# A change to a kernel

A Trainium2 kernel in raw Bass. Each change is traced through the code before it is run; then its result is given, and at the end why.

## The inputs

The reference program's inputs, by name, type and shape:

~~~text
x: float32 [3125, 64]
src: int32 [103125]
dst: int32 [103125]
edge_attr_64: float32 [103125, 64]
L0_gnn_enc_node_w: float32 [64, 64]
L0_gnn_enc_node_b: float32 [64]
L0_gnn_enc_edge_w: float32 [64, 64]
L0_gnn_enc_edge_b: float32 [64]
L0_gnn_ln_g: float32 [4, 64]
L0_gnn_ln_b: float32 [4, 64]
L0_gnn_mlp1_w: float32 [4, 64, 128]
L0_gnn_mlp1_b: float32 [4, 128]
L0_gnn_mlp_ln_g: float32 [4, 128]
L0_gnn_mlp_ln_b: float32 [4, 128]
L0_gnn_mlp2_w: float32 [4, 128, 64]
L0_gnn_mlp2_b: float32 [4, 64]
L0_gnn_t: float32 [4]
~~~

## The kernel

This version passes the check below. Parts that the changes do not touch are left out, as marked.

~~~python
import concourse.bass as bass
from concourse import mybir
from contextlib import ExitStack
P = 128
F = 64
HID = 128
LAYERS = 4
NODES = 3125
EDGES = 103125
NT = -(-NODES // P)
NP_ROWS = NT * P
HALVES = 2
CH = 1024
KT = CH // P
BANK = 512
SLOTS = 3
XS = 2
PB = 4
EA = -(-EDGES // HALVES)
EB = EDGES - EA
COLS = -(-EA // BANK) * BANK
NCH = -(-COLS // CH)
ROWS = P // HALVES
RC = COLS // ROWS
SKIP = (COLS - EA) // P
CHUNK_ROWS = P * HALVES * KT
BOUNDARY_ROW = NCH * CHUNK_ROWS
ZERO_ROW = BOUNDARY_ROW + 1
TABLE_ROWS = BOUNDARY_ROW + 2
EPS_MSG = 1e-7
LN_EPS = 1e-5
BIG = 1.5e38
FAR = 1 << 20
GROUPS = [(0, 4), (4, 4), (8, 4), (12, 4), (16, 4), (20, 3), (23, 2)]
NG = len(GROUPS)
TG = 4
H0_GROUPS = [(0, 7), (7, 7), (14, 7), (21, 4)]
KEEP_PIECES = [(0, 4), (4, 20), (20, 64)]
KEY_SLOTS = 3
assert ROWS * RC == COLS and sum(n for _, n in GROUPS) == NT and sum(n for _, n in H0_GROUPS) == NT
def width(c):
    return min(CH, COLS - c * CH)
def tiles(c):
    return width(c) // P
def pieces(c):
    return 2 * (width(c) // BANK)
def first_tile(c):
    return SKIP if c == 0 else 0
PIECES_BEFORE = [0]
for _c in range(NCH):
    PIECES_BEFORE.append(PIECES_BEFORE[-1] + pieces(_c))
GATHERS_BEFORE = [[0] for _ in range(SLOTS)]
for _c in range(NCH):
    GATHERS_BEFORE[_c % SLOTS].append(GATHERS_BEFORE[_c % SLOTS][-1] + HALVES * (tiles(_c) - first_tile(_c)))
assert NCH % SLOTS == 0
def gnn_kernel(nc, x_nodes, x_t, dst_stream, src_tiles, attr_t, enc_node_w, enc_node_b, enc_edge_w, enc_edge_b,
               ln_g, ln_b, mlp1, mlp_ln_g, mlp_ln_b, mlp2_w, mlp2_b, t_in,
               z_table, rows_table, keep_dram, keys_dram, out):
    f32, i32, u8 = mybir.dt.float32, mybir.dt.int32, mybir.dt.uint8
    ALU, ACT, AX = mybir.AluOpType, mybir.ActivationFunctionType, mybir.AxisListType
    dst_now = [dst_stream[h, 1:1 + COLS].rearrange("(r c) -> r c", c=RC) for h in range(HALVES)]
    dst_before = [dst_stream[h, 0:COLS].rearrange("(r c) -> r c", c=RC) for h in range(HALVES)]
    z_rows = z_table.rearrange("(t p) f -> p t f", p=P)
    rows_by_chunk = rows_table[0:BOUNDARY_ROW, :].rearrange("(c p h k) e -> c p h (k e)", c=NCH, p=P, h=HALVES)
    with ExitStack() as ctx:
        def sb(name, shape, dt=f32):
            return ctx.enter_context(nc.sbuf_tensor(name, shape, dt))
        def slots(name, n, shape, dt=f32):
            return [sb(f"{name}{s}", shape, dt) for s in range(n)]
        def sem(name):
            return ctx.enter_context(nc.semaphore(name))
        def sems(name, n):
            return [sem(f"{name}{s}") for s in range(n)]
        ident = sb("ident", [P, P])
# ... lines 75 to 98 left out
        carry = slots("carry", SLOTS, [P, 2])
        state_all = sb("state_all", [P, 2, 2, CH])
        state = [state_all[:, s] for s in range(2)]
        rows_all = sb("rows_all", [P, 2, HALVES, KT, 2, F])
        rows = [rows_all[:, s] for s in range(2)]
        below = state_all[:, :, :, :].rearrange("p a b c -> p (a b c)")[:, 0:NT * P].rearrange("p (t r) -> p t r", r=P)
        xT = rows_all[:, :, :, :, :, :].rearrange("p s h k q f -> p (s h k q f)")[0:F + 1, 0:NP_ROWS]
        ends = sb("ends", [1, 3 * P])
        ends_max = sb("ends_max", [1, F])
        ends_shift = sb("ends_shift", [1, P])
        ends_exp = sb("ends_exp", [1, P])
        ends_w = sb("ends_w", [1, 2, P])
        ends_row = sb("ends_row", [1, 2, F])
        zero_row = sb("zero_row", [1, 2 * F])
        x_sb = sb("x_sb", [P, NT, F])
        z_sb = sb("z_sb", [P, NT, F])
        h_sb = sb("h_sb", [P, NT, F])
        agg = sb("agg", [P, NT, 2 * F])
        na = slots("na", 2, [P, TG, F])
        nb = slots("nb", 2, [P, TG, F])
# ... lines 119 to 127 left out
        var1, sd1, rstd1 = (slots(n, 2, [P, TG]) for n in ("var1", "sd1", "rstd1"))
        var2, sd2, rstd2 = (slots(n, 2, [P, TG]) for n in ("var2", "sd2", "rstd2"))
        var3, sd3, rstd3, mean3 = (slots(n, 2, [P, TG]) for n in ("var3", "sd3", "rstd3", "mean3"))
        agg_flat = agg[:, :, :].rearrange("p t e -> p (t e)")
        keys = agg_flat[:, 0:RC]
        key_rows = [agg_flat[:, (1 + i) % KEY_SLOTS * RC:((1 + i) % KEY_SLOTS + 1) * RC] for i in range(KEY_SLOTS)]
        dnow = msg[0][:, 0:RC].bitcast(i32)
# ... lines 135 to 144 left out
        at_end = sb("at_end", [P, NT])
# ... lines 146 to 151 left out
        cnt_eq = sb("cnt_eq", [P, NT])
        in_b = sb("in_b", [P, NT])
        pos_f = sb("pos_f", [P, NT])
        col_i = sb("col_i", [P, NT], i32)
        chunk_i = sb("chunk_i", [P, NT], i32)
        tile_i = sb("tile_i", [P, NT], i32)
        lane_i = sb("lane_i", [P, NT], i32)
        chunk_f = sb("chunk_f", [P, NT])
        tile_f = sb("tile_f", [P, NT])
        lane_f = sb("lane_f", [P, NT])
        pos_i = sb("pos_i", [P, NT], i32)
        X = [ctx.enter_context(nc.psum_tensor(f"X{s}", [P, CH], f32)) for s in range(XS)]
        pt = [ctx.enter_context(nc.psum_tensor(f"pt{s}", [P, BANK], f32)) for s in range(PB)]
        in_bank = [X[0][:, s * BANK:(s + 1) * BANK] for s in range(2)]
        hid_bank = [X[1][:, s * BANK:(s + 1) * BANK] for s in range(2)]
        turn_bank = [pt[0], pt[1]]
        conv_bank = [pt[2], pt[3]]
        h0_bank = [in_bank[0], in_bank[1], hid_bank[0], hid_bank[1]]
        settled = sem("settled")
        x_landed, dst_landed, consts_landed, consts_set = sem("x_landed"), sem("dst_landed"), sem("consts_landed"), sem("consts_set")
# ... lines 172 to 180 left out
        attr_landed, gathered, stored = sems("attr_landed", SLOTS), sems("gathered", SLOTS), sems("stored", 2)
        x_ready, msg_ready, tm_ready, pen_ready = sem("x_ready"), sem("msg_ready"), sem("tm_ready"), sem("pen_ready")
        run_max, seg_max, seg_copied, shifted = sem("run_max"), sem("seg_max"), sem("seg_copied"), sem("shifted")
        exp_ready, dropped, drop_exp, carry_ready = sem("exp_ready"), sem("dropped"), sem("drop_exp"), sem("carry_ready")
        weighted, den_ready, num_ready = sem("weighted"), sem("den_ready"), sem("num_ready")
        turned, rows_ready = sem("turned"), sem("rows_ready")
        ends_t, ends_shifted, ends_exped, ends_step = sem("ends_t"), sem("ends_shifted"), sem("ends_exped"), sem("ends_step")
        ends_ready, ends_stored = sem("ends_ready"), sem("ends_stored")
        agg_gathered = sems("agg_gathered", NG)
# ... lines 190 to 197 left out
        N_X, N_DST, N_CONST, N_PARAM = 3, 6, 3, 7
        PREP_CHUNKS = range(1, 1 + NT)
        @block.sync
        def _(sp):
# ... lines 202 to 213 left out
            def load_attr(g):
                if g >= SLOTS:
                    sp.wait_ge(x_ready, g - SLOTS + 1)
                c = g % NCH
                sp.dma_start(attr[g % SLOTS][:, 0:width(c)], attr_t[c * P:(c + 1) * P, 0:width(c)])\
                    .then_inc(attr_landed[g % SLOTS], 16)
# ... lines 220 to 245 left out
            sp.wait_ge(consts_set, 4)
            sp.dma_start(rows_table[ZERO_ROW:ZERO_ROW + 1, :], zero_row[:, :]).then_inc(zero_stored, 16)
            loaded = 3
            for layer in range(LAYERS):
                for c in range(NCH):
                    g = layer * NCH + c
                    while loaded <= min(g + SLOTS + 2, (layer + 1) * NCH + SLOTS - 1, LAYERS * NCH - 1):
                        load_attr(loaded)
                        loaded += 1
                    sp.wait_ge(rows_ready, layer * PIECES_BEFORE[NCH] + PIECES_BEFORE[c + 1])
                    if tiles(c) == KT or layer == 0:
                        sp.dma_start(rows_by_chunk[c], rows[g % 2].rearrange("p h k q f -> p h (k q f)"))\
                            .then_inc(stored[g % 2], 16)
                    else:
                        sp.dma_start(rows_by_chunk[c][:, :, 0:tiles(c) * 2 * F],
                                     rows[g % 2][:, :, 0:tiles(c)].rearrange("p h k q f -> p h (k q f)"))\
                            .then_inc(stored[g % 2], 16)
                    if c == NCH - 1:
                        sp.wait_ge(ends_ready, layer + 1)
                        sp.dma_start(rows_table[BOUNDARY_ROW:BOUNDARY_ROW + 1, :],
                                     ends_row[:, :, :].rearrange("o q f -> o (q f)")).then_inc(ends_stored, 16)
                if layer < LAYERS - 1:
                    for i, (t, n) in enumerate(GROUPS):
                        sp.wait_ge(z_ready, layer * NG + i + 1)
# ... lines 270 to 280 left out
        def _(pool):
            nc.gpsimd.memset(ident[:, :], 0.0).then_inc(ident_set, 1)
            pool.wait_ge(ident_set, 1)
            nc.gpsimd.affine_select(out=ident[:, :], in_=ident[:, :], compare_op=ALU.not_equal, fill=1.0, base=0,
                                    pattern=[[-1, P]], channel_multiplier=1).then_inc(ident_set, 1)
# ... lines 286 to 289 left out
            def settle():
                pool.sem_inc(settled, 1)
            def gather_keys(i):
                if i == 0:
                    pool.wait_ge(rows_found, 1)
                    pool.wait_ge(keys_stored, 16)
                if i >= KEY_SLOTS:
                    pool.wait_ge(keys_counted, i - KEY_SLOTS + 1)
                settle()
                pool.indirect_dma_start(out=key_rows[i % KEY_SLOTS], out_offset=None, in_=keys_dram,
                                        in_offset=bass.IndirectOffsetOnAxis(ap=row_i[:, i:i + 1], axis=0))\
                    .then_inc(keys_gathered[i % KEY_SLOTS], 16)
            for layer in range(LAYERS):
                if layer == 0:
                    pool.wait_ge(idx_landed, 16)
                    pool.wait_ge(z_stored, 16 * len(H0_GROUPS))
                else:
                    pool.wait_ge(z_stored, 16 * (len(H0_GROUPS) + layer * NG))
                for c in range(NCH):
                    g = layer * NCH + c
                    s = g % SLOTS
                    if g >= SLOTS:
                        pool.wait_ge(x_ready, g - SLOTS + 1)
                    settle()
                    for n in range(first_tile(c) * HALVES, tiles(c) * HALVES):
# ... lines 315 to 317 left out
                            .then_inc(gathered[s], 16)
                    if layer == 0 and c in PREP_CHUNKS:
                        gather_keys(c - PREP_CHUNKS[0])
                pool.wait_ge(stored[0], 16 * ((layer + 1) * NCH // 2 + ((layer + 1) * NCH) % 2))
                pool.wait_ge(stored[1], 16 * ((layer + 1) * NCH // 2))
                pool.wait_ge(ends_stored, 16 * (layer + 1))
                if layer == 0:
                    pool.wait_ge(zero_stored, 16)
                    pool.wait_ge(pos_ready, 1)
                settle()
                for i, (t0, n) in enumerate(GROUPS):
# ... lines 329 to 333 left out
        def _(pe):
            pe.wait_ge(x_landed, 16 * N_X)
            pe.wait_ge(consts_set, 3)
            for i, (t0, n) in enumerate(H0_GROUPS):
                for t in range(t0, t0 + n):
# ... lines 339 to 343 left out
            pe.wait_ge(consts_landed, 16 * N_CONST)
            pe.wait_ge(pool_set, 2)
            pe.wait_ge(h0_copied, len(H0_GROUPS))
            def edge_sum(layer, c):
                g = layer * NCH + c
                s = g % SLOTS
                pe.wait_ge(attr_landed[s], 16 * (g // SLOTS + 1))
                x = X[g % XS]
                if g >= XS:
                    pe.wait_ge(num_ready, g - XS + 1)
                for b in range(0, width(c), BANK):
                    nc.tensor.matmul(x[:, b:b + BANK], enc_edge2[:, :], attr[s][:, b:b + BANK], start=True, stop=False)
                pe.wait_ge(gathered[s], 16 * (layer * GATHERS_BEFORE[s][-1] + GATHERS_BEFORE[s][c // SLOTS + 1]))
                for k in range(tiles(c)):
                    last = nc.tensor.matmul(x[:, k * P:(k + 1) * P], gath[s][:, k * P:(k + 1) * P], ident[:, :],
                                            is_transpose=True, start=False, stop=((k + 1) * P % BANK == 0))
                last.then_inc(x_ready, 1)
            def turn_states(layer, c):
                g = layer * NCH + c
                done = layer * PIECES_BEFORE[NCH] + PIECES_BEFORE[c]
                for q in range(2):
                    if q == 0:
                        pe.wait_ge(den_ready, g + 1)
                    else:
                        pe.wait_ge(num_ready, g + 1)
                    for b in range(0, width(c), BANK):
                        bank = pt[done % PB]
                        if done >= PB:
                            pe.wait_ge(rows_ready, done - PB + 1)
                        for k in range(BANK // P):
                            last = nc.tensor.transpose(bank[:, k * P:(k + 1) * P],
                                                       state[g % 2][:, q, b + k * P:b + (k + 1) * P], ident[:, :])
                        last.then_inc(turned, 1)
                        done += 1
            def turn_in(q, i, n):
                pe.wait_ge(in_ready, q + 1)
                for k in range(n):
                    last = nc.tensor.transpose(in_bank[q % 2][0:F, k * P:(k + 1) * P], node_in[q % 2][:, k, :], ident[:, :])
                last.then_inc(in_t, 1)
            def hidden(q, i, n, layer):
                pe.wait_ge(in_copied, q + 1)
                for k in range(n):
                    last = nc.tensor.matmul(hid_bank[q % 2][:, k * HID:(k + 1) * HID], inT[q % 2][:, k * P:(k + 1) * P],
                                            w1[:, layer, :], start=True, stop=True)
                last.then_inc(hidden_ready, 1)
            def turn_hid(q, i, n):
                pe.wait_ge(hid_ready, q + 1)
                for k in range(n):
                    last = nc.tensor.transpose(turn_bank[q % 2][:, k * P:(k + 1) * P], hid[q % 2][:, k, :], ident[:, :])
                last.then_inc(hid_t, 1)
            def convolve(q, i, n, layer):
                pe.wait_ge(hid_copied, q + 1)
                for k in range(n):
                    last = nc.tensor.matmul(conv_bank[q % 2][:, k * F:(k + 1) * F], hidT[q % 2][:, k * P:(k + 1) * P],
                                            w2[:, layer, :], start=True, stop=True)
                last.then_inc(conv_ready, 1)
            for layer in range(LAYERS):
                if layer > 0:
                    pe.wait_ge(h_added, layer * NG)
                edge_sum(layer, 0)
                for c in range(1, NCH):
                    edge_sum(layer, c)
                    turn_states(layer, c - 1)
                turn_states(layer, NCH - 1)
                g = layer * NCH + NCH - 1
                w = width(NCH - 1)
                last_col = [seg[g % SLOTS][:, 1:2], state[g % 2][:, 0, w - 1:w], state[g % 2][:, 1, w - 1:w]]
                for n, col in enumerate(last_col):
                    last = nc.tensor.matmul(in_bank[1][0:1, n * P:(n + 1) * P], col, ident[:, :], start=True, stop=True)
                last.then_inc(ends_t, 1)
                if layer == 0:
                    pe.wait_ge(weights_ready, 1)
                for i in range(NG + 1):
                    q = layer * NG + i
# ... lines 418 to 426 left out
        def _(act):
            def penalties(layer, c):
                g = layer * NCH + c
                s = g % SLOTS
                w = width(c)
                if layer == 0:
                    for i, (a, b) in enumerate(KEEP_PIECES):
                        if a * RC <= c * CH + w:
                            act.wait_ge(keep_landed[i], 16 * HALVES)
                if g >= SLOTS:
                    act.wait_ge(seg_max, g - SLOTS + 1)
                nc.scalar.activation(pen[s][:, 0:w + 1], keep8[:, c * CH:c * CH + w + 1], ACT.Copy,
                                     scale=BIG, bias=-BIG).then_inc(pen_ready, 1)
            def messages(layer, c):
                g = layer * NCH + c
                s = g % SLOTS
                w = width(c)
                act.wait_ge(x_ready, g + 1)
                if g >= SLOTS:
                    act.wait_ge(weighted, g - SLOTS + 1)
                nc.scalar.activation(msg[s][:, 0:w], X[g % XS][:, 0:w], ACT.Relu, bias=edge_bias[:, :]).then_inc(msg_ready, 1)
                act.wait_ge(msg_ready, g + 1)
                nc.scalar.activation(X[g % XS][:, 0:w], msg[s][:, 0:w], ACT.Copy, scale=tcol[:, layer:layer + 1])\
                    .then_inc(tm_ready, 1)
            def exponents(layer, c):
                g = layer * NCH + c
                s = g % SLOTS
                w = width(c)
                before = width((c - 1) % NCH)
                act.wait_ge(seg_copied, g + 1)
                nc.scalar.activation(drop[s][:, 0:1], seg[(g - 1) % SLOTS][:, 1:2], ACT.Relu, bias=seg[s][:, 0:1], scale=-1.0)\
                    .then_inc(dropped, 1)
                act.wait_ge(dropped, g + 1)
                nc.scalar.activation(drop[s][:, 1:2], drop[s][:, 0:1], ACT.Exp, scale=-1.0).then_inc(drop_exp, 1)
                act.wait_ge(drop_exp, g + 1)
                if g > 0:
                    act.wait_ge(num_ready, g)
                nc.scalar.activation(carry[s][:, :], state[(g - 1) % 2][:, :, before - 1], ACT.Copy, scale=drop[s][:, 1:2])\
                    .then_inc(carry_ready, 1)
                act.wait_ge(shifted, g + 1)
                nc.scalar.activation(X[g % XS][:, 0:w], X[g % XS][:, 0:w], ACT.Exp).then_inc(exp_ready, 1)
            def copy_rows(layer, c):
                g = layer * NCH + c
                done = layer * PIECES_BEFORE[NCH] + PIECES_BEFORE[c]
                k = BANK // P
                if g >= 2:
                    act.wait_ge(stored[g % 2], 16 * (g // 2))
                for part in range(2):
                    for b in range(width(c) // BANK):
                        act.wait_ge(turned, done + 1)
                        nc.scalar.activation(rows[g % 2][:, :, b * k:(b + 1) * k, part, :].rearrange("p h k f -> p k h f"),
                                             pt[done % PB][:, :].rearrange("p (k h f) -> p k h f", k=k, h=HALVES),
                                             ACT.Copy).then_inc(rows_ready, 1)
                        done += 1
            def denominators(layer, i):
                t, n = GROUPS[i]
                act.wait_ge(agg_gathered[i], 16 * n * (layer + 1))
                nc.scalar.activation(nb[(layer * NG + i) % 2][:, 0:n, :], agg[:, t:t + n, 0:F], ACT.Copy, bias=1e-16)\
                    .then_inc(nb_ready, 1)
            def copy_in(q, n):
                act.wait_ge(in_t, q + 1)
                nc.scalar.activation(inT[q % 2][0:F, 0:n * P], in_bank[q % 2][0:F, 0:n * P], ACT.Copy).then_inc(in_copied, 1)
            def square_hidden(q, n):
                act.wait_ge(hidden_ready, q + 1)
                nc.scalar.activation(sq1[q % 2][:, 0:n, :], hid_bank[q % 2][:, 0:n * HID].rearrange("p (k e) -> p k e", k=n),
                                     ACT.Square).then_inc(hidden_sq, 1)
            def deviation(count, ready, var, sd, n, scale, done):
                act.wait_ge(ready, count)
                nc.scalar.activation(sd[:, 0:n], var[:, 0:n], ACT.Sqrt, bias=eps_col[:, :], scale=scale).then_inc(done, 1)
            def copy_hid(q, n, layer):
                act.wait_ge(hid_t, q + 1)
                nc.scalar.activation(hidT[q % 2][:, 0:n * P], turn_bank[q % 2][:, 0:n * P], ACT.Relu,
                                     bias=b1c[:, layer:layer + 1], scale=g1c[:, layer:layer + 1]).then_inc(hid_copied, 1)
            def square_h(q, t, n):
                act.wait_ge(h_added, q + 1)
                nc.scalar.activation(sq2[q % 2][:, 0:n, :], h_sb[:, t:t + n, :], ACT.Square).then_inc(h_sq, 1)
            def write_z(q, t, n):
                act.wait_ge(zn_ready, q + 1)
                nc.scalar.activation(z_sb[:, t:t + n, :], zn[q % 2][:, 0:n, :], ACT.Relu).then_inc(z_ready, 1)
            def square_y(i, n):
                act.wait_ge(y_ready, i + 1)
                nc.scalar.activation(sq3[i % 2][:, 0:n, :], yn[i % 2][:, 0:n, :], ACT.Square).then_inc(y_sq, 1)
            for i, (t, n) in enumerate(H0_GROUPS):
                act.wait_ge(h0_ready, i + 1)
                nc.scalar.activation(z_sb[:, t:t + n, :], h0_bank[i][:, 0:n * F].rearrange("p (t f) -> p t f", f=F), ACT.Copy)\
                    .then_inc(h0_copied, 1)
            act.wait_ge(consts_landed, 16 * N_CONST)
            act.wait_ge(consts_set, 5)
            for layer in range(LAYERS):
                for c in range(NCH):
                    if c == 0:
                        penalties(layer, 0)
                        if layer == 0:
                            act.wait_ge(t_landed, 16)
                    messages(layer, c)
                    if c >= 2:
                        copy_rows(layer, c - 2)
                    exponents(layer, c)
                    if c < NCH - 1:
                        penalties(layer, c + 1)
                copy_rows(layer, NCH - 2)
                copy_rows(layer, NCH - 1)
                act.wait_ge(ends_shifted, layer + 1)
                nc.scalar.activation(ends_exp[:, :], ends_shift[:, :], ACT.Exp).then_inc(ends_exped, 1)
                if layer == 0:
                    act.wait_ge(params_landed, 16 * N_PARAM)
                denominators(layer, 0)
                for i in range(NG + 3):
# ... lines 535 to 556 left out
        def _(dve):
            v = nc.vector
            class Steps:
                def __init__(self, s):
                    self.s, self.n = s, 0
                def mark(self, ins):
                    self.n += 1
                    ins.then_inc(self.s, 1)
                def wait(self):
                    dve.wait_ge(self.s, self.n)
                def link(self, ins):
                    self.mark(ins)
                    self.wait()
# ... lines 570 to 605 left out
            p.link(v.tensor_scalar(row_f[:, :], row_f[:, :], float(ROWS - 1), None, ALU.add))
            v.tensor_copy(row_i[:, :], row_f[:, :]).then_inc(rows_found, 1)
            p.link(v.memset(state[1][:, :, width(NCH - 1) - 1:width(NCH - 1)], 0.0))
            def softmax_sums(layer, c):
                g = layer * NCH + c
                s = g % SLOTS
                w = width(c)
                x = X[g % XS][:, 0:w]
                dve.wait_ge(tm_ready, g + 1)
                dve.wait_ge(pen_ready, g + 1)
                if g > 0:
                    dve.wait_ge(seg_copied, g)
                v.tensor_tensor_scan(out=x, data0=pen[s][:, 0:w], data1=x, initial=seg[(g - 1) % SLOTS][:, 1:2],
                                     op0=ALU.add, op1=ALU.max).then_inc(run_max, 1)
                dve.wait_ge(run_max, g + 1)
                v.tensor_tensor_scan(out=x[:, ::-1], data0=pen[s][:, 1:w + 1][:, ::-1], data1=x[:, ::-1],
                                     initial=-BIG, op0=ALU.add, op1=ALU.max).then_inc(seg_max, 1)
                dve.wait_ge(seg_max, g + 1)
                v.tensor_copy(seg[s][:, :], X[g % XS][:, 0:w:w - 1]).then_inc(seg_copied, 1)
                dve.wait_ge(seg_copied, g + 1)
                v.scalar_tensor_tensor(out=x, in0=msg[s][:, 0:w], scalar=tcol[:, layer:layer + 1], in1=x,
                                       op0=ALU.mult, op1=ALU.subtract).then_inc(shifted, 1)
                keep = keep8[:, c * CH:c * CH + w]
                dve.wait_ge(exp_ready, g + 1)
                dve.wait_ge(carry_ready, g + 1)
                if g >= 2:
                    dve.wait_ge(turned, layer * PIECES_BEFORE[NCH] + PIECES_BEFORE[c - 1] if c >= 1 else
                                layer * PIECES_BEFORE[NCH] - pieces(NCH - 1))
                v.tensor_tensor_scan(out=state[g % 2][:, 0, 0:w], data0=keep, data1=x, initial=carry[s][:, 0:1],
                                     op0=ALU.mult, op1=ALU.add).then_inc(den_ready, 1)
                dve.wait_ge(den_ready, g + 1)
                v.tensor_tensor(x, x, msg[s][:, 0:w], ALU.mult).then_inc(weighted, 1)
                dve.wait_ge(weighted, g + 1)
                v.tensor_tensor_scan(out=state[g % 2][:, 1, 0:w], data0=keep, data1=x, initial=carry[s][:, 1:2],
                                     op0=ALU.mult, op1=ALU.add).then_inc(num_ready, 1)
            def count_keys(i):
                dve.wait_ge(keys_gathered[i % KEY_SLOTS], 16 * (i // KEY_SLOTS + 1))
# ... lines 643 to 649 left out
            def find_positions():
# ... lines 651 to 655 left out
                p.link(v.tensor_tensor(pos_f[:, :], pos_f[:, :], cnt_le[:, :], ALU.add))
                p.link(v.scalar_tensor_tensor(out=pos_f[:, :], in0=in_b[:, :], scalar=float(-COLS), in1=pos_f[:, :],
                                              op0=ALU.mult, op1=ALU.add))
                p.link(v.tensor_copy(col_i[:, :], pos_f[:, :]))
                p.mark(v.tensor_single_scalar(chunk_i[:, :], col_i[:, :], CH.bit_length() - 1, ALU.arith_shift_right))
                p.mark(v.tensor_single_scalar(tile_i[:, :], col_i[:, :], CH - P, ALU.bitwise_and))
                p.link(v.tensor_single_scalar(lane_i[:, :], col_i[:, :], P - 1, ALU.bitwise_and))
                p.mark(v.tensor_copy(chunk_f[:, :], chunk_i[:, :]))
                p.mark(v.tensor_copy(tile_f[:, :], tile_i[:, :]))
                p.link(v.tensor_copy(lane_f[:, :], lane_i[:, :]))
                p.mark(v.tensor_scalar(tile_f[:, :], tile_f[:, :], 1.0 / P, None, ALU.mult))
                p.link(v.tensor_scalar(pos_f[:, :], chunk_f[:, :], float(CHUNK_ROWS), None, ALU.mult))
                p.link(v.scalar_tensor_tensor(out=pos_f[:, :], in0=lane_f[:, :], scalar=float(HALVES * KT), in1=pos_f[:, :],
                                              op0=ALU.mult, op1=ALU.add))
                p.link(v.scalar_tensor_tensor(out=pos_f[:, :], in0=in_b[:, :], scalar=float(KT), in1=pos_f[:, :],
                                              op0=ALU.mult, op1=ALU.add))
                p.link(v.tensor_tensor(pos_f[:, :], pos_f[:, :], tile_f[:, :], ALU.add))
                p.link(v.tensor_scalar(lane_f[:, :], pos_f[:, :], -1.0, float(BOUNDARY_ROW), ALU.mult, ALU.add))
                p.link(v.tensor_tensor(lane_f[:, :], lane_f[:, :], at_end[:, :], ALU.mult))
                p.link(v.tensor_tensor(pos_f[:, :], pos_f[:, :], lane_f[:, :], ALU.add))
                p.link(v.tensor_scalar(pos_f[:, :], pos_f[:, :], float(-ZERO_ROW), None, ALU.add))
                p.link(v.tensor_tensor(pos_f[:, :], pos_f[:, :], cnt_eq[:, :], ALU.mult))
                p.link(v.tensor_scalar(pos_f[:, :], pos_f[:, :], float(ZERO_ROW), None, ALU.add))
                v.tensor_copy(pos_i[:, :], pos_f[:, :]).then_inc(pos_ready, 1)
            def centre_weights():
                dve.wait_ge(params_landed, 16 * N_PARAM)
# ... lines 682 to 697 left out
            def merge_ends(layer):
                e = ns
                dve.wait_ge(ends_t, layer + 1)
                e.link(v.tensor_copy(ends[:, :], in_bank[1][0:1, 0:3 * P]))
                e.link(v.tensor_scalar(ends[:, F:P], ends[:, F:P], pen_same[0:1, :], None, ALU.add))
                e.link(v.tensor_tensor(ends_max[:, :], ends[:, 0:F], ends[:, F:P], ALU.max))
                e.mark(v.tensor_tensor(ends_shift[:, 0:F], ends[:, 0:F], ends_max[:, :], ALU.subtract))
                v.tensor_tensor(ends_shift[:, F:P], ends[:, F:P], ends_max[:, :], ALU.subtract).then_inc(ends_shifted, 1)
                dve.wait_ge(ends_exped, layer + 1)
                e.mark(v.tensor_tensor(ends_w[:, 0, :], ends[:, P:2 * P], ends_exp[:, :], ALU.mult))
                e.link(v.tensor_tensor(ends_w[:, 1, :], ends[:, 2 * P:3 * P], ends_exp[:, :], ALU.mult))
                v.tensor_tensor(ends_row[:, :, :], ends_w[:, :, 0:F], ends_w[:, :, F:P], ALU.add).then_inc(ends_ready, 1)
            def numerators(layer, i):
                t, n = GROUPS[i]
                s = (layer * NG + i) % 2
                dve.wait_ge(agg_gathered[i], 16 * n * (layer + 1))
                ns.mark(v.scalar_tensor_tensor(out=na[s][:, 0:n, :], in0=agg[:, t:t + n, 0:F], scalar=EPS_MSG,
                                               in1=agg[:, t:t + n, F:2 * F], op0=ALU.mult, op1=ALU.add))
            def root(count, ready, sd, rstd, n):
                dve.wait_ge(ready, count)
                ns.link(v.reciprocal(rstd[:, 0:n], sd[:, 0:n]))
            def scaled(dst, src, rstd, n, size):
                return v.tensor_tensor(dst, src, rstd[:, 0:n].unsqueeze(2).broadcast_to([P, n, size]), ALU.mult)
# ... lines 721 to 783 left out
            for layer in range(LAYERS):
# ... lines 785 to 793 left out
                        dve.wait_ge(h_added, layer * NG)
                        ns.link(v.tensor_tensor(h_sb[:, :, :], h_sb[:, :, :], b2[:, layer:layer + 1, :].broadcast_to([P, NT, F]),
                                                ALU.add))
                merge_ends(layer)
                nodes(layer)
def kernel(x, src, dst, edge_attr_64, L0_gnn_enc_node_w, L0_gnn_enc_node_b, L0_gnn_enc_edge_w, L0_gnn_enc_edge_b,
           L0_gnn_ln_g, L0_gnn_ln_b, L0_gnn_mlp1_w, L0_gnn_mlp1_b, L0_gnn_mlp_ln_g, L0_gnn_mlp_ln_b, L0_gnn_mlp2_w,
           L0_gnn_mlp2_b, L0_gnn_t):
    import numpy as np
    import concourse.bacc as bacc
    from concourse.bass_utils import run_bass_kernel_spmd
    def arr(a):
        return np.asarray(a)
    x, src, dst, attr = arr(x), arr(src), arr(dst), arr(edge_attr_64)
    x_pad = np.zeros((NP_ROWS, F), x.dtype)
    x_pad[:NODES] = x
    def streams(a, front):
        s = np.zeros((HALVES, front + COLS) + a.shape[1:], a.dtype)
        s[0, front + COLS - EA:] = a[:EA]
        s[1, front + COLS - EB:] = a[EA:][::-1]
        return s
    def chunked(a):
        s = np.zeros((HALVES, NCH * CH) + a.shape[2:], a.dtype)
        s[:, :COLS] = a
        return s.reshape((HALVES, NCH) + ((CH,) if a.ndim > 2 else (KT, P)) + a.shape[2:])
    dst_s = streams(dst, 1)
    dst_s[0, :1 + COLS - EA] = -1
    dst_s[1, :1 + COLS - EB] = FAR
    dst_s[0, 0], dst_s[1, 0] = -2, 2 * FAR
    src_s = chunked(streams(src, 0)).transpose(3, 1, 2, 0).reshape(P, NCH * KT * HALVES)
    attr_s = chunked(streams(attr, 0)).transpose(1, 0, 3, 2).reshape(NCH * P, CH)
    nxt = list(range(1, LAYERS)) + [0]
    mlp1 = np.concatenate([arr(L0_gnn_mlp1_w), arr(L0_gnn_mlp1_b)[:, None, :]], axis=1)
    arrays = {
        "x_nodes": x_pad.reshape(NT, P, F).transpose(1, 0, 2),
        "x_t": x_pad.T,
        "dst_stream": dst_s,
        "src_tiles": src_s,
        "attr_t": attr_s,
        "enc_node_w": arr(L0_gnn_enc_node_w),
        "enc_node_b": arr(L0_gnn_enc_node_b).reshape(1, F),
        "enc_edge_w": arr(L0_gnn_enc_edge_w),
        "enc_edge_b": np.concatenate([arr(L0_gnn_enc_edge_b)] * HALVES).reshape(P, 1),
        "ln_g": arr(L0_gnn_ln_g)[nxt].reshape(1, LAYERS, F),
        "ln_b": arr(L0_gnn_ln_b)[nxt].reshape(1, LAYERS, F),
        "mlp1": mlp1.transpose(1, 0, 2),
        "mlp_ln_g": arr(L0_gnn_mlp_ln_g).T,
        "mlp_ln_b": arr(L0_gnn_mlp_ln_b).T,
        "mlp2_w": arr(L0_gnn_mlp2_w).transpose(1, 0, 2),
        "mlp2_b": arr(L0_gnn_mlp2_b).reshape(1, LAYERS, F),
        "t_in": arr(L0_gnn_t).reshape(1, LAYERS),
    }
    arrays = {k: np.ascontiguousarray(a) for k, a in arrays.items()}
    nc = bacc.Bacc("TRN2", target_bir_lowering=False, num_devices=1)
    args = [nc.dram_tensor(k, a.shape, mybir.dt.from_np(a.dtype), kind="ExternalInput").ap() for k, a in arrays.items()]
    f32 = mybir.dt.float32
    args.append(nc.dram_tensor("z_table", (NP_ROWS, F), f32).ap())
    args.append(nc.dram_tensor("rows_table", (TABLE_ROWS, 2 * F), f32).ap())
    args.append(nc.dram_tensor("keep_dram", (P, RC), mybir.dt.uint8).ap())
    args.append(nc.dram_tensor("keys_dram", (P, RC), f32).ap())
    args.append(nc.dram_tensor("y_out", (NODES, F), f32, kind="ExternalOutput").ap())
    gnn_kernel(nc, *args)
    r = run_bass_kernel_spmd(nc, [arrays], core_ids=[0])
    return r.results[0]["y_out"]
~~~

## The check

Each version is built for the chip and then run in the instruction-level simulator with its race detector on. The run must end, and the outputs must be finite and agree with the reference within bounds. A version can fail by a data race, a semaphore race, a deadlock, NaN or inf, wrong values, a read of memory that it has not written, or a refusal by the build. The simulator fills memory that was never written with NaN and refuses most reads of bytes that still belong to an earlier tile.

## Change 1, to the kernel above

~~~diff
--- before.py
+++ after.py
@@ -14,8 +14,10 @@
 KT = CH // P
 BANK = 512
 SLOTS = 3
-XS = 2
-PB = 4
+XS = 3
+SQ = 32
+NSQ = CH // SQ
+FB = F // SQ
 EA = -(-EDGES // HALVES)
 EB = EDGES - EA
 COLS = -(-EA // BANK) * BANK
@@ -23,8 +25,7 @@
 ROWS = P // HALVES
 RC = COLS // ROWS
 SKIP = (COLS - EA) // P
-CHUNK_ROWS = P * HALVES * KT
-BOUNDARY_ROW = NCH * CHUNK_ROWS
+BOUNDARY_ROW = NCH * CH * HALVES
 ZERO_ROW = BOUNDARY_ROW + 1
 TABLE_ROWS = BOUNDARY_ROW + 2
 EPS_MSG = 1e-7
@@ -42,13 +43,8 @@
     return min(CH, COLS - c * CH)
 def tiles(c):
     return width(c) // P
-def pieces(c):
-    return 2 * (width(c) // BANK)
 def first_tile(c):
     return SKIP if c == 0 else 0
-PIECES_BEFORE = [0]
-for _c in range(NCH):
-    PIECES_BEFORE.append(PIECES_BEFORE[-1] + pieces(_c))
 GATHERS_BEFORE = [[0] for _ in range(SLOTS)]
 for _c in range(NCH):
     GATHERS_BEFORE[_c % SLOTS].append(GATHERS_BEFORE[_c % SLOTS][-1] + HALVES * (tiles(_c) - first_tile(_c)))
@@ -61,7 +57,7 @@
     dst_now = [dst_stream[h, 1:1 + COLS].rearrange("(r c) -> r c", c=RC) for h in range(HALVES)]
     dst_before = [dst_stream[h, 0:COLS].rearrange("(r c) -> r c", c=RC) for h in range(HALVES)]
     z_rows = z_table.rearrange("(t p) f -> p t f", p=P)
-    rows_by_chunk = rows_table[0:BOUNDARY_ROW, :].rearrange("(c p h k) e -> c p h (k e)", c=NCH, p=P, h=HALVES)
+    rows_by_chunk = rows_table[0:BOUNDARY_ROW, :].rearrange("(c b i h) (f e) -> c i (h f) b e", c=NCH, i=SQ, h=HALVES, f=FB)
     with ExitStack() as ctx:
         def sb(name, shape, dt=f32):
             return ctx.enter_context(nc.sbuf_tensor(name, shape, dt))
@@ -99,16 +95,16 @@
         carry = slots("carry", SLOTS, [P, 2])
         state_all = sb("state_all", [P, 2, 2, CH])
         state = [state_all[:, s] for s in range(2)]
-        rows_all = sb("rows_all", [P, 2, HALVES, KT, 2, F])
+        rows_all = sb("rows_all", [P, 2, NSQ, 2, SQ])
         rows = [rows_all[:, s] for s in range(2)]
         below = state_all[:, :, :, :].rearrange("p a b c -> p (a b c)")[:, 0:NT * P].rearrange("p (t r) -> p t r", r=P)
-        xT = rows_all[:, :, :, :, :, :].rearrange("p s h k q f -> p (s h k q f)")[0:F + 1, 0:NP_ROWS]
+        xT = rows_all[:, :, :, :, :].rearrange("p s b q j -> p (s b q j)")[0:F + 1, 0:NP_ROWS]
         ends = sb("ends", [1, 3 * P])
         ends_max = sb("ends_max", [1, F])
         ends_shift = sb("ends_shift", [1, P])
         ends_exp = sb("ends_exp", [1, P])
         ends_w = sb("ends_w", [1, 2, P])
-        ends_row = sb("ends_row", [1, 2, F])
+        ends_row = sb("ends_row", [1, FB, 2, SQ])
         zero_row = sb("zero_row", [1, 2 * F])
         x_sb = sb("x_sb", [P, NT, F])
         z_sb = sb("z_sb", [P, NT, F])
@@ -128,6 +124,7 @@
         var1, sd1, rstd1 = (slots(n, 2, [P, TG]) for n in ("var1", "sd1", "rstd1"))
         var2, sd2, rstd2 = (slots(n, 2, [P, TG]) for n in ("var2", "sd2", "rstd2"))
         var3, sd3, rstd3, mean3 = (slots(n, 2, [P, TG]) for n in ("var3", "sd3", "rstd3", "mean3"))
+        agg_parts = agg[:, :, :].rearrange("p t (f q j) -> p t f q j", q=2, j=SQ)
         agg_flat = agg[:, :, :].rearrange("p t e -> p (t e)")
         keys = agg_flat[:, 0:RC]
         key_rows = [agg_flat[:, (1 + i) % KEY_SLOTS * RC:((1 + i) % KEY_SLOTS + 1) * RC] for i in range(KEY_SLOTS)]
@@ -152,20 +149,14 @@
         cnt_eq = sb("cnt_eq", [P, NT])
         in_b = sb("in_b", [P, NT])
         pos_f = sb("pos_f", [P, NT])
-        col_i = sb("col_i", [P, NT], i32)
-        chunk_i = sb("chunk_i", [P, NT], i32)
-        tile_i = sb("tile_i", [P, NT], i32)
-        lane_i = sb("lane_i", [P, NT], i32)
-        chunk_f = sb("chunk_f", [P, NT])
-        tile_f = sb("tile_f", [P, NT])
-        lane_f = sb("lane_f", [P, NT])
+        to_end = sb("to_end", [P, NT])
         pos_i = sb("pos_i", [P, NT], i32)
         X = [ctx.enter_context(nc.psum_tensor(f"X{s}", [P, CH], f32)) for s in range(XS)]
-        pt = [ctx.enter_context(nc.psum_tensor(f"pt{s}", [P, BANK], f32)) for s in range(PB)]
+        pt = [ctx.enter_context(nc.psum_tensor(f"pt{s}", [P, BANK], f32)) for s in range(2)]
         in_bank = [X[0][:, s * BANK:(s + 1) * BANK] for s in range(2)]
         hid_bank = [X[1][:, s * BANK:(s + 1) * BANK] for s in range(2)]
-        turn_bank = [pt[0], pt[1]]
-        conv_bank = [pt[2], pt[3]]
+        turn_bank = [X[2][:, s * BANK:(s + 1) * BANK] for s in range(2)]
+        conv_bank = [pt[0], pt[1]]
         h0_bank = [in_bank[0], in_bank[1], hid_bank[0], hid_bank[1]]
         settled = sem("settled")
         x_landed, dst_landed, consts_landed, consts_set = sem("x_landed"), sem("dst_landed"), sem("consts_landed"), sem("consts_set")
@@ -183,7 +174,7 @@
         run_max, seg_max, seg_copied, shifted = sem("run_max"), sem("seg_max"), sem("seg_copied"), sem("shifted")
         exp_ready, dropped, drop_exp, carry_ready = sem("exp_ready"), sem("dropped"), sem("drop_exp"), sem("carry_ready")
         weighted, den_ready, num_ready = sem("weighted"), sem("den_ready"), sem("num_ready")
-        turned, rows_ready = sem("turned"), sem("rows_ready")
+        den_turned, rows_ready = sem("den_turned"), sem("rows_ready")
         ends_t, ends_shifted, ends_exped, ends_step = sem("ends_t"), sem("ends_shifted"), sem("ends_exped"), sem("ends_step")
         ends_ready, ends_stored = sem("ends_ready"), sem("ends_stored")
         agg_gathered = sems("agg_gathered", NG)
@@ -252,18 +243,14 @@
                     while loaded <= min(g + SLOTS + 2, (layer + 1) * NCH + SLOTS - 1, LAYERS * NCH - 1):
                         load_attr(loaded)
                         loaded += 1
-                    sp.wait_ge(rows_ready, layer * PIECES_BEFORE[NCH] + PIECES_BEFORE[c + 1])
-                    if tiles(c) == KT or layer == 0:
-                        sp.dma_start(rows_by_chunk[c], rows[g % 2].rearrange("p h k q f -> p h (k q f)"))\
-                            .then_inc(stored[g % 2], 16)
-                    else:
-                        sp.dma_start(rows_by_chunk[c][:, :, 0:tiles(c) * 2 * F],
-                                     rows[g % 2][:, :, 0:tiles(c)].rearrange("p h k q f -> p h (k q f)"))\
-                            .then_inc(stored[g % 2], 16)
+                    sp.wait_ge(rows_ready, g + 1)
+                    n = width(c) // SQ
+                    sp.dma_start(rows_by_chunk[c][:, :, 0:n, :],
+                                 rows[g % 2][:, 0:n].rearrange("(a i) b q j -> i a b (q j)", i=SQ)).then_inc(stored[g % 2], 16)
                     if c == NCH - 1:
                         sp.wait_ge(ends_ready, layer + 1)
                         sp.dma_start(rows_table[BOUNDARY_ROW:BOUNDARY_ROW + 1, :],
-                                     ends_row[:, :, :].rearrange("o q f -> o (q f)")).then_inc(ends_stored, 16)
+                                     ends_row[:, :, :, :].rearrange("o f q j -> o (f q j)")).then_inc(ends_stored, 16)
                 if layer < LAYERS - 1:
                     for i, (t, n) in enumerate(GROUPS):
                         sp.wait_ge(z_ready, layer * NG + i + 1)
@@ -358,23 +345,6 @@
                     last = nc.tensor.matmul(x[:, k * P:(k + 1) * P], gath[s][:, k * P:(k + 1) * P], ident[:, :],
                                             is_transpose=True, start=False, stop=((k + 1) * P % BANK == 0))
                 last.then_inc(x_ready, 1)
-            def turn_states(layer, c):
-                g = layer * NCH + c
-                done = layer * PIECES_BEFORE[NCH] + PIECES_BEFORE[c]
-                for q in range(2):
-                    if q == 0:
-                        pe.wait_ge(den_ready, g + 1)
-                    else:
-                        pe.wait_ge(num_ready, g + 1)
-                    for b in range(0, width(c), BANK):
-                        bank = pt[done % PB]
-                        if done >= PB:
-                            pe.wait_ge(rows_ready, done - PB + 1)
-                        for k in range(BANK // P):
-                            last = nc.tensor.transpose(bank[:, k * P:(k + 1) * P],
-                                                       state[g % 2][:, q, b + k * P:b + (k + 1) * P], ident[:, :])
-                        last.then_inc(turned, 1)
-                        done += 1
             def turn_in(q, i, n):
                 pe.wait_ge(in_ready, q + 1)
                 for k in range(n):
@@ -400,11 +370,8 @@
             for layer in range(LAYERS):
                 if layer > 0:
                     pe.wait_ge(h_added, layer * NG)
-                edge_sum(layer, 0)
-                for c in range(1, NCH):
+                for c in range(NCH):
                     edge_sum(layer, c)
-                    turn_states(layer, c - 1)
-                turn_states(layer, NCH - 1)
                 g = layer * NCH + NCH - 1
                 w = width(NCH - 1)
                 last_col = [seg[g % SLOTS][:, 1:2], state[g % 2][:, 0, w - 1:w], state[g % 2][:, 1, w - 1:w]]
@@ -465,23 +432,11 @@
                     .then_inc(carry_ready, 1)
                 act.wait_ge(shifted, g + 1)
                 nc.scalar.activation(X[g % XS][:, 0:w], X[g % XS][:, 0:w], ACT.Exp).then_inc(exp_ready, 1)
-            def copy_rows(layer, c):
-                g = layer * NCH + c
-                done = layer * PIECES_BEFORE[NCH] + PIECES_BEFORE[c]
-                k = BANK // P
-                if g >= 2:
-                    act.wait_ge(stored[g % 2], 16 * (g // 2))
-                for part in range(2):
-                    for b in range(width(c) // BANK):
-                        act.wait_ge(turned, done + 1)
-                        nc.scalar.activation(rows[g % 2][:, :, b * k:(b + 1) * k, part, :].rearrange("p h k f -> p k h f"),
-                                             pt[done % PB][:, :].rearrange("p (k h f) -> p k h f", k=k, h=HALVES),
-                                             ACT.Copy).then_inc(rows_ready, 1)
-                        done += 1
             def denominators(layer, i):
                 t, n = GROUPS[i]
                 act.wait_ge(agg_gathered[i], 16 * n * (layer + 1))
-                nc.scalar.activation(nb[(layer * NG + i) % 2][:, 0:n, :], agg[:, t:t + n, 0:F], ACT.Copy, bias=1e-16)\
+                nc.scalar.activation(nb[(layer * NG + i) % 2][:, 0:n, :].rearrange("p t (f j) -> p t f j", f=FB),
+                                     agg_parts[:, t:t + n, :, 0, :], ACT.Copy, bias=1e-16)\
                     .then_inc(nb_ready, 1)
             def copy_in(q, n):
                 act.wait_ge(in_t, q + 1)
@@ -519,13 +474,9 @@
                         if layer == 0:
                             act.wait_ge(t_landed, 16)
                     messages(layer, c)
-                    if c >= 2:
-                        copy_rows(layer, c - 2)
                     exponents(layer, c)
                     if c < NCH - 1:
                         penalties(layer, c + 1)
-                copy_rows(layer, NCH - 2)
-                copy_rows(layer, NCH - 1)
                 act.wait_ge(ends_shifted, layer + 1)
                 nc.scalar.activation(ends_exp[:, :], ends_shift[:, :], ACT.Exp).then_inc(ends_exped, 1)
                 if layer == 0:
@@ -606,6 +557,13 @@
             p.link(v.tensor_scalar(row_f[:, :], row_f[:, :], float(ROWS - 1), None, ALU.add))
             v.tensor_copy(row_i[:, :], row_f[:, :]).then_inc(rows_found, 1)
             p.link(v.memset(state[1][:, :, width(NCH - 1) - 1:width(NCH - 1)], 0.0))
+            def turn_numerators(layer, c):
+                g = layer * NCH + c
+                w = width(c)
+                dve.wait_ge(num_ready, g + 1)
+                dve.wait_ge(den_turned, g + 1)
+                v.transpose(rows[g % 2][:, 0:w // SQ, 1, :], state[g % 2][:, 1, 0:w].rearrange("p (b j) -> p b j", j=SQ))\
+                    .then_inc(rows_ready, 1)
             def softmax_sums(layer, c):
                 g = layer * NCH + c
                 s = g % SLOTS
@@ -625,16 +583,21 @@
                 dve.wait_ge(seg_copied, g + 1)
                 v.scalar_tensor_tensor(out=x, in0=msg[s][:, 0:w], scalar=tcol[:, layer:layer + 1], in1=x,
                                        op0=ALU.mult, op1=ALU.subtract).then_inc(shifted, 1)
+                if c > 0:
+                    turn_numerators(layer, c - 1)
                 keep = keep8[:, c * CH:c * CH + w]
                 dve.wait_ge(exp_ready, g + 1)
                 dve.wait_ge(carry_ready, g + 1)
                 if g >= 2:
-                    dve.wait_ge(turned, layer * PIECES_BEFORE[NCH] + PIECES_BEFORE[c - 1] if c >= 1 else
-                                layer * PIECES_BEFORE[NCH] - pieces(NCH - 1))
+                    dve.wait_ge(rows_ready, g - 1)
                 v.tensor_tensor_scan(out=state[g % 2][:, 0, 0:w], data0=keep, data1=x, initial=carry[s][:, 0:1],
                                      op0=ALU.mult, op1=ALU.add).then_inc(den_ready, 1)
                 dve.wait_ge(den_ready, g + 1)
                 v.tensor_tensor(x, x, msg[s][:, 0:w], ALU.mult).then_inc(weighted, 1)
+                if g >= 2:
+                    dve.wait_ge(stored[g % 2], 16 * (g // 2))
+                v.transpose(rows[g % 2][:, 0:w // SQ, 0, :], state[g % 2][:, 0, 0:w].rearrange("p (b j) -> p b j", j=SQ))\
+                    .then_inc(den_turned, 1)
                 dve.wait_ge(weighted, g + 1)
                 v.tensor_tensor_scan(out=state[g % 2][:, 1, 0:w], data0=keep, data1=x, initial=carry[s][:, 1:2],
                                      op0=ALU.mult, op1=ALU.add).then_inc(num_ready, 1)
@@ -656,23 +619,11 @@
                 p.link(v.tensor_tensor(pos_f[:, :], pos_f[:, :], cnt_le[:, :], ALU.add))
                 p.link(v.scalar_tensor_tensor(out=pos_f[:, :], in0=in_b[:, :], scalar=float(-COLS), in1=pos_f[:, :],
                                               op0=ALU.mult, op1=ALU.add))
-                p.link(v.tensor_copy(col_i[:, :], pos_f[:, :]))
-                p.mark(v.tensor_single_scalar(chunk_i[:, :], col_i[:, :], CH.bit_length() - 1, ALU.arith_shift_right))
-                p.mark(v.tensor_single_scalar(tile_i[:, :], col_i[:, :], CH - P, ALU.bitwise_and))
-                p.link(v.tensor_single_scalar(lane_i[:, :], col_i[:, :], P - 1, ALU.bitwise_and))
-                p.mark(v.tensor_copy(chunk_f[:, :], chunk_i[:, :]))
-                p.mark(v.tensor_copy(tile_f[:, :], tile_i[:, :]))
-                p.link(v.tensor_copy(lane_f[:, :], lane_i[:, :]))
-                p.mark(v.tensor_scalar(tile_f[:, :], tile_f[:, :], 1.0 / P, None, ALU.mult))
-                p.link(v.tensor_scalar(pos_f[:, :], chunk_f[:, :], float(CHUNK_ROWS), None, ALU.mult))
-                p.link(v.scalar_tensor_tensor(out=pos_f[:, :], in0=lane_f[:, :], scalar=float(HALVES * KT), in1=pos_f[:, :],
+                p.link(v.scalar_tensor_tensor(out=pos_f[:, :], in0=pos_f[:, :], scalar=float(HALVES), in1=in_b[:, :],
                                               op0=ALU.mult, op1=ALU.add))
-                p.link(v.scalar_tensor_tensor(out=pos_f[:, :], in0=in_b[:, :], scalar=float(KT), in1=pos_f[:, :],
-                                              op0=ALU.mult, op1=ALU.add))
-                p.link(v.tensor_tensor(pos_f[:, :], pos_f[:, :], tile_f[:, :], ALU.add))
-                p.link(v.tensor_scalar(lane_f[:, :], pos_f[:, :], -1.0, float(BOUNDARY_ROW), ALU.mult, ALU.add))
-                p.link(v.tensor_tensor(lane_f[:, :], lane_f[:, :], at_end[:, :], ALU.mult))
-                p.link(v.tensor_tensor(pos_f[:, :], pos_f[:, :], lane_f[:, :], ALU.add))
+                p.link(v.tensor_scalar(to_end[:, :], pos_f[:, :], -1.0, float(BOUNDARY_ROW), ALU.mult, ALU.add))
+                p.link(v.tensor_tensor(to_end[:, :], to_end[:, :], at_end[:, :], ALU.mult))
+                p.link(v.tensor_tensor(pos_f[:, :], pos_f[:, :], to_end[:, :], ALU.add))
                 p.link(v.tensor_scalar(pos_f[:, :], pos_f[:, :], float(-ZERO_ROW), None, ALU.add))
                 p.link(v.tensor_tensor(pos_f[:, :], pos_f[:, :], cnt_eq[:, :], ALU.mult))
                 p.link(v.tensor_scalar(pos_f[:, :], pos_f[:, :], float(ZERO_ROW), None, ALU.add))
@@ -706,13 +657,16 @@
                 dve.wait_ge(ends_exped, layer + 1)
                 e.mark(v.tensor_tensor(ends_w[:, 0, :], ends[:, P:2 * P], ends_exp[:, :], ALU.mult))
                 e.link(v.tensor_tensor(ends_w[:, 1, :], ends[:, 2 * P:3 * P], ends_exp[:, :], ALU.mult))
-                v.tensor_tensor(ends_row[:, :, :], ends_w[:, :, 0:F], ends_w[:, :, F:P], ALU.add).then_inc(ends_ready, 1)
+                v.tensor_tensor(ends_row[:, :, :, :].rearrange("o f q j -> o q f j"),
+                                ends_w[:, :, 0:F].rearrange("o q (f j) -> o q f j", f=FB),
+                                ends_w[:, :, F:P].rearrange("o q (f j) -> o q f j", f=FB), ALU.add).then_inc(ends_ready, 1)
             def numerators(layer, i):
                 t, n = GROUPS[i]
                 s = (layer * NG + i) % 2
                 dve.wait_ge(agg_gathered[i], 16 * n * (layer + 1))
-                ns.mark(v.scalar_tensor_tensor(out=na[s][:, 0:n, :], in0=agg[:, t:t + n, 0:F], scalar=EPS_MSG,
-                                               in1=agg[:, t:t + n, F:2 * F], op0=ALU.mult, op1=ALU.add))
+                ns.mark(v.scalar_tensor_tensor(out=na[s][:, 0:n, :].rearrange("p t (f j) -> p t f j", f=FB),
+                                               in0=agg_parts[:, t:t + n, :, 0, :], scalar=EPS_MSG,
+                                               in1=agg_parts[:, t:t + n, :, 1, :], op0=ALU.mult, op1=ALU.add))
             def root(count, ready, sd, rstd, n):
                 dve.wait_ge(ready, count)
                 ns.link(v.reciprocal(rstd[:, 0:n], sd[:, 0:n]))
@@ -794,6 +748,7 @@
                         dve.wait_ge(h_added, layer * NG)
                         ns.link(v.tensor_tensor(h_sb[:, :, :], h_sb[:, :, :], b2[:, layer:layer + 1, :].broadcast_to([P, NT, F]),
                                                 ALU.add))
+                turn_numerators(layer, NCH - 1)
                 merge_ends(layer)
                 nodes(layer)
 def kernel(x, src, dst, edge_attr_64, L0_gnn_enc_node_w, L0_gnn_enc_node_b, L0_gnn_enc_edge_w, L0_gnn_enc_edge_b,
~~~

### Trace

1. The hunks, in order.
- Constants: `XS` 2→3; `PB`, `pieces` and `PIECES_BEFORE` go; `SQ=32`, `NSQ=32`, `FB=2` arrive; `BOUNDARY_ROW = NCH*CH*HALVES`.
- `rows_by_chunk`, `rows_all`, `xT`, `ends_row`, `agg_parts`: new layouts.
- Integer scratch goes, `to_end` arrives. PSUM: three `X`, two `pt`; `turn_bank` moves to X[2], `conv_bank` to pt[0..1].
- Semaphore `turned` becomes `den_turned`.
- SP: store waits `rows_ready >= g+1`, with a new access pattern.
- PE: `turn_states` and its calls are deleted.
- ACT: `copy_rows` is deleted; `denominators` reads `agg_parts`.
- DVE: two transposes per chunk, new waits, simpler `find_positions`, new views in `merge_ends` and `numerators`, and a final `turn_numerators`.

2. Constants. EA = 51563, COLS = 101·512 = 51712, NCH = 51, with widths 1024 for c=0..49 and 512 for c=50. 51 % 3 = 0, so chunk 50 always uses X[2], chunk 49 X[1] and chunk 48 X[0]. `BOUNDARY_ROW` = 51·2048 = 104448, the old value too. PSUM per partition: 3·4 KiB + 2·2 KiB = 16 KiB, exactly the memory. `rows_all` is 2·32·2·32 = 4096 floats, as before, and `xT` needs 3200. Space closes.

3. Does the new row layout agree with its index? The transpose turns each 32×32 block, so rows[32a+i, b, q, j] = state[32a+j, q, 32b+i]. With a = 2h+f, the store puts it at row c·2048 + (32b+i)·2 + h, element f·64 + q·32 + j. `find_positions` now forms pos·2 + in_b, the same row. `agg_parts` splits as (f q j), and `ends_row` has that order. The indices agree, and the largest value, 104449, is exact in fp32.

4. Is the store operand safe? `rows[g % 2][:, 0:n].rearrange("(a i) b q j -> i a b (q j)", i=SQ)` leads with i (one partition per step) and then steps a by 32 partitions. The Trainium skill, on DMA, warns that an SBUF-side pattern whose non-leading dim steps whole partitions builds and runs, but the partition comes from dim 0 only, with an exemption for a destination walked through a shape register. This is a source, so the warning applies: on silicon the a=1..3 blocks would be misread. Whether the simulator copies that reading or the flat one is not shown by the lines. This stays an open hazard.

5. DVE slots. At g=0 the numerator transpose of chunk 0 is issued inside chunk 1, after `shifted`; it waits `num_ready >= 1` and `den_turned >= 1`, and raises `rows_ready` to 1. At g=2, `rows_ready >= 1` holds state[0] until both transposes of chunk 0 are complete. The denominator transpose waits `stored[0] >= 16` before rewriting rows[0]; the numerator transpose follows through `den_turned`. At g=51 (layer 1, c=0) the wait is `rows_ready >= 50`, while the end of layer 0 has already issued the 51st transpose, so it can be met. Could ACT still be reading state[(g-1)%2] for the carry when chunk g+1 rewrites it? DVE waits `carry_ready` of g+1 first, and ACT issues in order with completion gates in between. Closed.

6. Store deadlock? SP waits for `rows_ready >= g+1` right before chunk g's store. For c=50, `turn_numerators(layer, NCH - 1)` precedes `merge_ends`, so the store can go before SP asks for `ends_ready`. The next use of a rows slot waits on an earlier store. No cycle appears. The unwritten half of chunk 50's table rows is named by no position below COLS.

7. The removed PE block. `turn_states(layer, c)` carried `pe.wait_ge(den_ready, g + 1)` and `pe.wait_ge(num_ready, g + 1)`. Its last call, for NCH-1, stood just before the `last_col` matmuls. What waits remain? After the change PE runs `edge_sum(layer, 50)` and goes directly to

`nc.tensor.matmul(in_bank[1][0:1, n * P:(n + 1) * P], col, ident[:, :], start=True, stop=True)`

with cols `seg[g % SLOTS][:, 1:2]`, `state[g % 2][:, 0, w - 1:w]` and `state[g % 2][:, 1, w - 1:w]`. No wait stands between them.

8. Does something inside `edge_sum` order those reads? In layer 0, g = 50. The waits are `attr_landed[2]`, `num_ready >= 50-3+1 = 48` and `gathered[2]`. `num_ready >= 48` means chunks 0..47 are finished. `seg[2]` column 1 and the last column of state[0] for chunk 50 are written by DVE only after chunk 50's `x_ready`, the increment PE raises on its final transpose: ACT must make `msg_ready` and `tm_ready`, then DVE scan twice, copy seg, wait for `exp_ready`, and scan the states. PE meanwhile issues the three matmuls at once. DVE's writes and PE's reads of the same bytes have no semaphore between them in that direction. state[0] column 511 then holds chunk 48's value and seg[2] chunk 47's.

9. The output bank. `in_bank[1]` is X[0][:, 512:1024], the second half of chunk 48's block, and g%3=0 gives X[0]. PE only knows that chunk 47 is finished (`num_ready >= 48`). Chunk 48's ACT and DVE passes over X[0], such as `v.tensor_tensor(x, x, msg...)` and the last scan, may still be in progress while PE writes bank 1 in partition 0. The chain through `gathered[2]` for chunk 50 goes through `x_ready` of earlier chunks, which PE itself raises, and reaches nothing of chunk 48's ACT and DVE passes. So this is a second unordered pair; the Trainium skill says that PSUM must be guarded by bank × quadrant and that a collision is an error.

10. Does a later wait rescue the reads? `merge_ends` has DVE wait `ends_t >= layer + 1`, so DVE waits for PE. It does not make PE wait for DVE. The `weights_ready` wait in layer 0 comes after the matmuls. Nothing closes step 8; it recurs in all four layers.

11. Remaining places. X[2] as `turn_bank` is reached only after `in_ready`, `in_copied` and `hid_ready`, which follow DVE's `merge_ends` and so chunk 50's last scan; the node loop is partly left out. At layer starts `h_added` covers the banks as before. `denominators`, `numerators` and the `ends_w` sum take four dims with the partition first, all on SBUF. `below` over `state_all` is used in lines left out.

12. Weighing. Step 8 is certain from the printed lines on every schedule: the only waits ordering PE's end-of-layer reads went with `turn_states`. Step 9 is a PSUM conflict from the same missing wait. Step 4 is met earlier in time but rests on how the simulator treats the pattern. The stale columns would also give wrong boundary sums, yet the unordered accesses come before any output comparison. The forecast is a data race at the `last_col` matmuls of layer 0.

Verdict before the run: it fails with a data race (chance of passing: 4 in 100).

### Result

The version was refused by the build.

~~~text
AssertionError: Cannot rearrange SBTensorHandle or PSumTensorHandle across different partitions
  line 810, in kernel: gnn_kernel(nc, *args)
  line 191, in gnn_kernel: @block.sync
  line 249, in _: rows[g % 2][:, 0:n].rearrange("(a i) b q j -> i a b (q j)", i=SQ)).then_inc(stored[g % 2], 16)
~~~

## Trying a fix

Step 4 found line 249's operand: `(a i) b q j -> i a b (q j)` splits the partition dimension of `rows[g % 2]`, which the build refuses outright. Separate 32-partition stores supply the layout. Steps 7 to 9's lost PE wait is mended too.

~~~diff
--- before.py
+++ after.py
@@ -245,7 +245,9 @@
                         loaded += 1
                     sp.wait_ge(rows_ready, g + 1)
-                    n = width(c) // SQ
-                    sp.dma_start(rows_by_chunk[c][:, :, 0:n, :],
-                                 rows[g % 2][:, 0:n].rearrange("(a i) b q j -> i a b (q j)", i=SQ)).then_inc(stored[g % 2], 16)
+                    n = NSQ if layer == 0 else width(c) // SQ
+                    for a in range(P // SQ):
+                        sp.dma_start(rows_by_chunk[c][:, a, 0:n, :],
+                                     rows[g % 2][a * SQ:(a + 1) * SQ, 0:n].rearrange("p b q j -> p b (q j)"))\
+                            .then_inc(stored[g % 2], 16)
                     if c == NCH - 1:
                         sp.wait_ge(ends_ready, layer + 1)
@@ -306,6 +308,6 @@
                     if layer == 0 and c in PREP_CHUNKS:
                         gather_keys(c - PREP_CHUNKS[0])
-                pool.wait_ge(stored[0], 16 * ((layer + 1) * NCH // 2 + ((layer + 1) * NCH) % 2))
-                pool.wait_ge(stored[1], 16 * ((layer + 1) * NCH // 2))
+                pool.wait_ge(stored[0], 16 * (P // SQ) * ((layer + 1) * NCH // 2 + ((layer + 1) * NCH) % 2))
+                pool.wait_ge(stored[1], 16 * (P // SQ) * ((layer + 1) * NCH // 2))
                 pool.wait_ge(ends_stored, 16 * (layer + 1))
                 if layer == 0:
@@ -375,4 +377,5 @@
                 g = layer * NCH + NCH - 1
                 w = width(NCH - 1)
+                pe.wait_ge(num_ready, g + 1)
                 last_col = [seg[g % SLOTS][:, 1:2], state[g % 2][:, 0, w - 1:w], state[g % 2][:, 1, w - 1:w]]
                 for n, col in enumerate(last_col):
@@ -596,5 +599,5 @@
                 v.tensor_tensor(x, x, msg[s][:, 0:w], ALU.mult).then_inc(weighted, 1)
                 if g >= 2:
-                    dve.wait_ge(stored[g % 2], 16 * (g // 2))
+                    dve.wait_ge(stored[g % 2], 16 * (P // SQ) * (g // 2))
                 v.transpose(rows[g % 2][:, 0:w // SQ, 0, :], state[g % 2][:, 0, 0:w].rearrange("p (b j) -> p b j", j=SQ))\
                     .then_inc(den_turned, 1)
~~~

Each store keeps its partitions in dimension 0. Four stores raise `stored` by 64 per chunk, and all three printed waits scale alike. `num_ready >= g + 1` orders the boundary reads and bank write, without a cycle. Layer 0 again stores the whole last block, so no table row stays unwritten; its upper half is chunk 48's data. The new risk is a refusal of the three-dimensional `v.transpose` views, which the first error hid. Chance of passing: 68 in 100.

The patched version passed the check.

The check passes, so the sliced stores build and the raised counts hold; the patched version was not run on a chip. The patch cures the fault for the check and keeps the change's DVE transposes and layout. It gives up the single store per chunk, which becomes four DMAs. Neither the PE wait nor the full last block in layer 0 was tested alone, so neither is proven necessary by a run.

## Why change 1 failed

The rule that decides the case comes from the message: the builder refuses a `rearrange` of an SBUF or PSUM tensor across different partitions. Here `(a i)` splits the partition dimension and `i a` puts the block index behind the partition within the block. The Trainium skill, on SBUF, gives the reason for such a rule: an operand's partitions come from dim 0 alone.

The replaced store, `"p h k q f -> p h (k q f)"`, kept p whole and leading, so the rule was never touched there.

On a chip. The build refuses this version, so no program exists and nothing reaches a chip.

The trace in hindsight. Step 4 quoted the right operand and saw its 32-partition step. It then asked only whether the simulator would read it flat or along one partition, and never whether `rearrange` would accept it. It relied on the DMA warning it had cited, that such a pattern builds and runs; the message disagrees for this call. The split `(a i)` on dim 0 of `rows_all` was printed.

Step 12 ranked that hazard below the race, though a builder refusal precedes any run.

The race of steps 7 to 10 follows from the printed lines but was not run. The patched version does not have it: `pe.wait_ge(num_ready, g + 1)` precedes the `last_col` matmuls.

Step 8 overstated one value: state[0] column 511 may still be chunk 46's, since only chunks 0 to 47 are known finished.

Step 6 passed over the lost `layer == 0` case, which the patched version restores with `n = NSQ if layer == 0`; the effect of leaving it out was not run.

To carry over. When a change adds or rewrites a `rearrange` of an SBUF or PSUM tensor, for a DMA or for an engine operand, check that it leaves the partition dim whole and leading. If a DMA must reorder partition blocks, look for separate DMAs on partition slices with the semaphore counts raised to match.
